# A change to a kernel

A Trainium2 kernel in raw Bass. Each change is traced through the code before it is run; then its result is given, and at the end why.

## The inputs

From the reference program:

~~~python
kernel_name = 'mk_gnn_preln_d2_gnn_r16_6123b6'
~~~

The reference program's inputs, by name, type and shape:

~~~text
x: float32 [3125, 256]
src: int32 [100000]
dst: int32 [100000]
edge_weight: float32 [100000]
L0_gnn_W1: float32 [256, 256]
L0_gnn_b1: float32 [256]
L0_gnn_g1: float32 [256]
L0_gnn_be1: float32 [256]
L0_gnn_W2: float32 [256, 256]
L0_gnn_b2: float32 [256]
L0_gnn_g2: float32 [256]
L0_gnn_be2: float32 [256]
L0_gnn_Wp: float32 [256, 256]
L0_gnn_bp: float32 [256]
L1_gnn_W1: float32 [256, 512]
L1_gnn_attn_l1: float32 [8, 64]
L1_gnn_attn_r1: float32 [8, 64]
L1_gnn_W2: float32 [512, 256]
L1_gnn_attn_l2: float32 [1, 256]
L1_gnn_attn_r2: float32 [1, 256]
~~~

## The kernel

This version passes the check below. Parts that the changes do not touch are left out, as marked.

~~~python
from contextlib import ExitStack
import concourse.bass as bass
from concourse import mybir
F32 = mybir.dt.float32
I32 = mybir.dt.int32
BF16 = mybir.dt.bfloat16
F8 = mybir.dt.float8e4
ALU = mybir.AluOpType
ACT = mybir.ActivationFunctionType
AX = mybir.AxisListType.X
P = 128
N = 3125
NB = 25
NP = NB * P
LAST = N - (NB - 1) * P
E = 100000
CH = 256
NC = 391
EP = NC * CH
J = EP // P
JH = J // 2
EH = P * JH
NS = E // CH + NB
N1 = EP // P
NG = (J + 15) // 16
GW = 20 * P
D = 256
BIG = 1.0e30
EPS = 1e-5
SPLIT = 13
GRP = 5
NR = 10
W1 = 520
OT = {8: 3, 1: 4}
WIN = 4
S = 1568
SB = 16
NSL = 13
SL0 = 8
SW = NSL * P
RB = 3
NPAIR = 392
NHEX = 49
HX = NB * 64
WC = NB * WIN
W2 = 2 * WC
SG = 2
DG = 6
STEPS = DG * NB
PC = 5 * 512
NPC = 3
R2 = 8
TB = 8
SMALL = 64
class Steps:
    def __init__(self, sem):
        self.sem, self.n, self.at = sem, 0, {}
    def inc(self, name=None):
        self.n += 1
        if name is not None:
            self.at[name] = self.n
        return self.sem, 1
    def last(self):
        return self.sem, self.n
    def __call__(self, *name):
        return self.sem, self.at[name if len(name) > 1 else name[0]]
def schedule(*stages):
    for i in range(NB + max(lag for lag, _ in stages)):
        for lag, name in sorted(stages, key=lambda st: -st[0]):
            if 0 <= i - lag < NB:
                yield name, i - lag
ORDER = [NB - 1] + list(range(NB - 1))
PLACE = {b: o for o, b in enumerate(ORDER)}
BEGIN = []
# ... lines 75 to 77 left out
def chain(*stages):
    at = {}
    for t in range(BEGIN[-1] + max(lag for lag, _ in stages) + 1):
        at[t] = [(name, t - lag) for lag, name in sorted(stages, key=lambda st: -st[0])]
        at[t] = [(name, BEGIN.index(t0)) for name, t0 in at[t] if t0 in BEGIN]
    return at
# ... lines 84 to 86 left out
TAILED = PLACE[4 * (DG - 1)]
HEADS2 = list(schedule((0, "elu"), (1, "elu2"), (2, "turn"), (4, "product"), (6, "keep")))
TURN = {}
# ... lines 90 to 98 left out
FETCHED = range(20, 24)
GROUPS = {8: [g_ for g_ in range(NG) if g_ not in FETCHED], 1: list(range(NG))}
OWN = [g_ for g_ in range(NG) if g_ % 5 in (1, 3)][:NB - 6]
SRC_AT = {g_: i_ + 2 for i_, g_ in enumerate(OWN)}
# ... lines 103 to 105 left out
ARG_AHEAD, OUT_BEHIND = 2, 6
ROWS2 = [6, 0, 1, 2, 3, 4, 5]
NTH2 = {k_: i_ + 1 for i_, k_ in enumerate(ROWS2)}
def blocks_of(k):
    return range(4 * k, min(4 * k + 4, NB))
JOBS = {0: ["zer"], 1: ["bits", "border"], 5: ["kidx"], 60: ["border sources"], 45: ["pas"], 75: ["counts"], 77: ["plan"],
# ... lines 112 to 127 left out
PREP = {}
# ... lines 129 to 132 left out
def program(nc, x, src, dst, ew, w1, b1, g1, be1, w2, b2, g2, be2, wp, bp,
            gw1, al1, ar1, gw2, al2, ar2, out):
    ctx = ExitStack()
    with ctx:
        def sb(name, shape, dt=F32):
            return ctx.enter_context(nc.sbuf_tensor(name, shape, dt))
        def sem(name):
            return ctx.enter_context(nc.semaphore(name))
        def dram(name, shape, dt=F32):
            return nc.dram_tensor(name, shape, dt).ap()
# ... lines 143 to 193 left out
        exb = sb("exb", [P, 8, 16])
# ... lines 195 to 215 left out
        ps = ctx.enter_context(nc.psum_tensor("ps", [P, 8 * 512], F32))
        def bank(i):
            return ps[:, 512 * i:512 * (i + 1)]
# ... lines 219 to 222 left out
        def bc(ap, shape):
            return ap.to_broadcast(shape)
        def col(ap, w):
            return bc(ap.rearrange("p (k o) -> p k o", o=1), [P, ap.shape[1], w])
        def every(ap, n):
            return bc(ap.rearrange("p (o d) -> p o d", o=1), [P, n, ap.shape[1]])
        a1f = a1[:, :, :].rearrange("p b n -> p (b n)")
        exps_ps = bank(7)[:, 0:128].rearrange("p (q w) -> p q w", q=8)
# ... lines 231 to 237 left out
        last = a3[0:1, 5500:5500 + 3 * P].bitcast(I32)
# ... lines 239 to 286 left out
        acc1 = a0[:, :]
# ... lines 288 to 311 left out
        def ysl(slot, K=2):
            return yt[:, :, :].rearrange("p u n -> p (u n)")[:, P * K * slot:P * K * (slot + 1)]
# ... lines 314 to 331 left out
        ex_in = [sem(f"ex_in{q}") for q in range(8)]
# ... lines 333 to 345 left out
        head_oh, head_mm, head_add, head_mul, head_ex = (sem(n) for n in ("head_oh", "head_mm", "head_add", "head_mul", "head_ex"))
        act_elu, act_heads2 = sem("act_elu"), sem("act_heads2")
        pool_clear, pool_own = sem("pool_clear"), sem("pool_own")
        el_out, el_in = sem("el_out"), sem("el_in")
        act_own = sem("act_own")
        V = Steps(sem("vector_step"))
        NCONST = 17
        NACC = [3 if i == 0 else 2 for i in range(DG)]
        def acc_count(number, i):
            return (number - 1) * sum(NACC) + sum(NACC[:i])
        SCALED = {}
# ... lines 357 to 361 left out
        def block_of(e, regs, s, table):
            if s % 4 == 0:
                k = s // P
                e.load(regs, table[k:k + 1, s % P:s % P + 4])
            return e.snap(regs[s % 4], min_val=0, max_val=NB - 1)
        def vector(e):
            regs = [e.alloc_register(f"vb{i}") for i in range(4)]
            def plan(sh, n, top, o, ci, name):
# ... lines 370 to 385 left out
                e.wait_ge(*V.last())
                e.tensor_scalar(cs, cs, float(top - 1), None, ALU.min).then_inc(*V.inc())
                e.wait_ge(*V.last())
                e.tensor_copy(smalli[:, ci:ci + n], cs).then_inc(*V.inc(name))
            def fold(g, at, k, i, n, c, H):
                e.wait_ge(*V.last())
                e.tensor_tensor(ftmp[:, 0:n], g[:, k, 0:n], at[:, i, :], ALU.mult).then_inc(*V.inc())
                e.wait_ge(*V.last())
                e.tensor_reduce(g[:, k, c:c + H], ftmp[:, 0:n].rearrange("p (h d) -> p h d", h=H), AX, ALU.add).then_inc(*V.inc())
            def stats(b, ap, name):
                e.bn_stats(stat[:, b, :], ap).then_inc(*V.inc())
                e.wait_ge(*V.last())
                e.bn_aggr(mv[:, b, :], stat[:, b, :]).then_inc(*V.inc(name))
# ... lines 399 to 443 left out
            e.wait_ge(*V.last())
            e.scalar_tensor_tensor(out=vs, in0=vs, scalar=float(W2), in1=bkf, op0=ALU.mult, op1=ALU.add).then_inc(*V.inc("slot numbers"))
            e.wait_ge(pe_prep, PREP["regs"])
            e.tensor_copy(at_tab[:, :], bank(4)[0:NSL, 0:P]).then_inc(*V.inc())
# ... lines 448 to 483 left out
            def by_slot(t, s0, w):
                return bc(t[:, s0:s0 + SB].rearrange("p (g o s) -> p g o s", g=SB // SG, o=1), [P, SB // SG, w, SG])
            def by_column(w):
                return bc(iox[:, 0:w, :].rearrange("p (o d) s -> p o d s", o=1), [P, SB // SG, w, SG])
# ... lines 488 to 499 left out
            def job(name):
# ... lines 501 to 558 left out
                elif kind == "neg":
# ... lines 560 to 567 left out
                    else:
                        e.wait_ge(*V.last())
                        e.tensor_reduce(acol[:, 0:2], negh[:, :].rearrange("p (u n) -> p u n", u=2), AX, ALU.min).then_inc(*V.inc())
                        e.tensor_reduce(acol[:, 2:4], negt[:, :].rearrange("p (u n) -> p u n", u=2), AX, ALU.min).then_inc(*V.inc("least"))
                        for c in (0, JH):
                            e.tensor_tensor_scan(firstm[:, c:c + JH], negh[:, c:c + JH], negh[:, c:c + JH], 0.0, ALU.add, ALU.min).then_inc(*V.inc())
                            e.tensor_tensor_scan(lastm[:, c:c + JH][:, ::-1], negt[:, c:c + JH][:, ::-1], negt[:, c:c + JH][:, ::-1], 0.0,
                                                 ALU.add, ALU.min).then_inc(*V.inc("row ends"))
                elif kind == "pas":
                    e.wait_ge(pe_prep, PREP["pas"])
# ... lines 578 to 661 left out
            def own_rows(number, t):
                i, hi = divmod(t, NB)
                if not 0 <= hi - 4 * i < 4:
                    return
                q = DG * 5 * (number - 1) + t // 5
                x = 2 * (hi - 4 * i)
                d = piece[q % NPC].rearrange("p (x n) -> p x n", x=8)[:, x:x + 2, 64 * (hi % 5):64 * (hi % 5 + 1)]
                e.wait_ge(piece_in[q % NPC], 16 * (q // NPC + 1))
                e.tensor_tensor(d, d, ident[:, :].rearrange("p (x n) -> p x n", x=2), ALU.add).then_inc(*V.inc(("own rows", number, t)))
# ... lines 671 to 703 left out
            def one_hots(g):
                u = g % 2
                e.wait_ge(ob_in[u], 80 * (g // 2 + 1))
                if g >= 2:
                    e.wait_ge(oo_out[u], 16 * (g // 2))
                e.tensor_scalar(obo[:, u, 0:16 * P], obb[:, u, 0:16 * P], pidx[:, :], None, ALU.is_equal, saturate=False).then_inc(*V.inc())
                e.tensor_scalar(obo[:, u, 16 * P:GW], obb[:, u, 16 * P:GW], kidx[:, :], None, ALU.not_equal, saturate=False).then_inc(*V.inc(("one hots", g)))
            def own_blocks():
                nb = small[:, 0:400].bitcast(BF16).rearrange("p (t h b) -> p t h b", t=4, h=8)
                e.tensor_scalar(nb, bc(ident[:, 0:100].rearrange("p (t o b) -> p t o b", t=4, o=1), [P, 4, 8, NB]),
                                -BIG, None, ALU.mult).then_inc(*V.inc())
# ... lines 715 to 725 left out
            def sweep(o, xx, f, h, init, back=False, c0=0, c1=JH, name=None):
                st = -1 if back else 1
                e.tensor_tensor_scan(o[:, c0:c1, h][:, ::st], f[:, c0:c1][:, ::st], xx[:, c0:c1, h][:, ::st], init, ALU.add, ALU.max).then_inc(*V.inc(name))
            half = lambda t, u: t[:, JH * u:JH * (u + 1)]
            def tables(H, el_sb, r):
                W = H * NB
# ... lines 732 to 742 left out
            def found(H, i, to):
                W = H * NB
                per, stride = LOOK[H]
                g, q, m, _ = LOOKUPS[H][i]
                pp = pbig[i % 3 if H == 1 else RING["look", i][0]][:, 0:per * stride].rearrange("p (t w) -> p t w", w=stride)
                e.wait_ge(pe_look, LOOK0[H] + i + 1)
                e.tensor_reduce(to, pp[:, 0:m, 0:W].rearrange("p t (h d) -> p t h d", d=NB), AX, ALU.max).then_inc(*V.inc(("found", H, i)))
            heads = lambda t: t.rearrange("p (j h) -> p j h", h=8)
            def border():
                t = a0[:, 9800:10000].rearrange("p (h b) -> p h b", h=8)
                e.tensor_tensor(t, elr[:, :, 0:8].rearrange("p b h -> p h b"), bc(bsrc[:, :].rearrange("p (o b) -> p o b", o=1), [P, 8, NB]),
                                ALU.add).then_inc(*V.inc())
                e.wait_ge(*V.last())
                e.tensor_reduce(bcol[:, :], t, AX, ALU.max).then_inc(*V.inc("border col"))
# ... lines 757 to 803 left out
            def largest(u, pause, s=0):
                fv, o = heads(fvs), (elv, ers[1])[u]
                e.wait_ge(*V.last())
                for h in range(8):
                    sweep(fv, fv, half(negt, u), h, -BIG, True)
                    yield
                V.at["max col", u] = V.n
                MARK["max col", u] = SLOT[0]
                yield from pause()
                e.wait_ge(pe_carry, PEC["max", u])
                for w in range(2):
                    rev = slice(None, None, -1 if w else 1)
                    to = ctm[:, 2 * u + w, 0:P] if w else ctm[:, 2 * u, 1:P + 1]
                    init = -BIG if u == w else ctm[:, 2, 0:1] if u else ctm[:, 1, P:P + 1]
                    e.tensor_tensor_scan(to[:, rev], pas[:, w, P * u:P * (u + 1)][:, rev], mp[0][0:8, P * w:P * (w + 1)][:, rev], init,
                                         ALU.add, ALU.max).then_inc(*V.inc(("max ct", u)))
                MARK["max ct", u] = SLOT[0]
                yield from pause()
                e.wait_ge(pe_carry, PEC["max in", u])
                e.tensor_copy(cin[:, 2 + 2 * u:4 + 2 * u, :], mp[0][:, 256:272].rearrange("p (w h) -> p w h", w=2)).then_inc(*V.inc(("cin", u)))
                e.wait_ge(*V.last())
                for m, w in ((firstm, 0), (lastm, 1)):
                    for h in range(8):
                        e.scalar_tensor_tensor(out=fv[:, :, h], in0=half(m, u), scalar=cin[:, 2 + 2 * u + w, h:h + 1], in1=fv[:, :, h],
                                               op0=ALU.add, op1=ALU.max).then_inc(*V.inc())
                        yield
                    e.wait_ge(*V.last())
                hf = JH * 4
                for i, (xx, y) in enumerate(((0, hf), (hf, JH * 8))):
                    e.tensor_tensor(fvs[:, xx:y], o[:, xx:y], fvs[:, xx:y], ALU.subtract).then_inc(*V.inc(("less max", u, i)))
                    yield
                MARK["less max", u] = SLOT[0]
            def first_half():
                tables(8, elr[:, :, 0:8], a0[:, 9600:9800].rearrange("p (h b) -> p h b", h=8))
                border()
                def pause():
                    i0 = SLOT[0]
                    while SLOT[0] < i0 + 3:
                        yield
                def beside():
                    yield from er_sweeps(pause)
                    for c0, c1 in ((0, 148), (148, 292)):
                        while found_a[0] < c1:
                            yield
                        yield from leaky(0, c0, c1)
                found_a = [0]
                steps = beside()
                for i in range(LOOKS_A):
                    g, q, m, _ = LOOKUPS[8][i]
                    j0 = 16 * g + q
                    if j0 + m <= JH:
                        found(8, i, heads(elv)[:, j0:j0 + m, :])
                    else:
                        for _ in steps:
                            pass
                        found(8, i, small[:, 400:432].rearrange("p (t h) -> p t h", h=8))
                        e.wait_ge(*V.last())
                        n = JH - j0
                        e.tensor_copy(elv[:, 8 * j0:8 * JH], small[:, 400:400 + 8 * n]).then_inc(*V.inc())
                        e.tensor_tensor(ers[1][:, 0:8 * (m - n)], ers[1][:, 0:8 * (m - n)], small[:, 400 + 8 * n:400 + 8 * m], ALU.add).then_inc(*V.inc())
                    found_a[0] = j0 + m
                    SLOT[0] = i
                    if i >= ER_AT:
                        next(steps, None)
                e.wait_ge(el_in, 16 * 16 * len(FETCHED))
                for _ in leaky(0, 292, JH):
                    pass
                for _ in largest(0, lambda: ()):
                    pass
                e.wait_ge(*V.last())
                e.memset(acc1[:, 0:3136], 0.0).then_inc(*V.inc("acc clear"))
            found_to = [0]
            def found_b(i):
                g, q, m, _ = LOOKUPS[8][i]
                n = (i - LOOKS_A) % 4
                t = foundb[(i - LOOKS_A) // 4 % 2]
                found(8, i, t[:, 32 * n:32 * n + 8 * m].rearrange("p (t h) -> p t h", h=8))
                if n == 3 or i == len(LOOKUPS[8]) - 1:
                    to = 16 * g + q + m - JH
                    w = 32 * n + 8 * m
                    o = ers[1][:, 8 * to - w:8 * to]
                    e.wait_ge(*V.last())
                    e.tensor_tensor(o, o, t[:, 0:w], ALU.add).then_inc(*V.inc())
                    found_to[0] = to
            def second_half():
                def pause():
                    s0 = SLOT[0]
                    while SLOT[0] < s0 + 2:
                        yield
                for c0, c1 in ((0, 132), (132, 264), (264, JH)):
                    while found_to[0] < c1:
                        yield
                    if c0 == 0:
                        e.wait_ge(exs_out, 32)
                    yield from leaky(1, c0, c1)
                yield from largest(1, pause)
            def source_block(g):
                m = min(16, J - 16 * g)
                e.tensor_tensor(ohh2[SRC_AT[g]][:, 0:m, :], every(iotab[:, 0:NB], m), col(hib2[:, 16 * g:16 * g + m], NB), ALU.is_equal).then_inc(*V.inc())
            def attention2():
                e.memset(mxn, 0.0).then_inc(*V.inc("mxn clear"))
                e.tensor_scalar(els[:, 0, :], elr[:, :, 0], 0.8, None, ALU.mult).then_inc(*V.inc())
                e.tensor_scalar(els[:, 1, :], elr[:, :, 0], 0.2, None, ALU.mult).then_inc(*V.inc("el parts"))
# ... lines 907 to 909 left out
                for g in range(NG):
                    m = min(16, J - 16 * g)
                    if g + 1 < NG and g + 1 not in OWN:
                        source_block(g + 1)
                    e.wait_ge(pe_look, LOOK0[1] + g + 1)
# ... lines 915 to 932 left out
                def node_rows(k):
                    e.wait_ge(mxn_in[k], 16 * len(blocks_of(k)))
                    c = slice(4 * k, min(4 * k + 4, NB))
                    er = elr[:, c, 1]
                    e.tensor_tensor(mxn[:, c], mxn[:, c], er, ALU.add).then_inc(*V.inc())
                    e.wait_ge(*V.last())
                    e.scalar_tensor_tensor(out=mxn[:, c], in0=mxn[:, c], scalar=0.2, in1=mxn[:, c], op0=ALU.mult, op1=ALU.max).then_inc(*V.inc())
                    e.wait_ge(*V.last())
                    e.tensor_tensor(rn[:, 0, c], er, mxn[:, c], ALU.subtract).then_inc(*V.inc())
                    e.scalar_tensor_tensor(out=rn[:, 1, c], in0=er, scalar=0.2, in1=mxn[:, c], op0=ALU.mult, op1=ALU.subtract).then_inc(*V.inc(("node rows", k)))
                def node_row(k):
                    w = min(512, NP - 512 * k)
                    e.wait_ge(rows2_mm, 2 * NTH2[k])
                    e.tensor_copy(rows_d[1][:, 512 * k:512 * k + w], bank(4 * (k % 2) + 1)[:, 0:w]).then_inc(*V.inc(("row of nodes", k)))
                def argument(t):
                    i, hi = TILES2[t]
                    c0, w = (512 * i, 512) if i >= 0 else (512 * DG, SMALL)
                    if t >= R2:
                        e.wait_ge(coef_mm, t - R2 + 1)
                    if hi == 0:
                        e.wait_ge(act_rows, NTH2[i % 7])
                        e.wait_ge(*V("row of nodes", i % 7))
                    e.scalar_tensor_tensor(out=coef[t % R2][:, 0:w], in0=rows_d[0][:, c0:c0 + w], scalar=els[:, 0, hi:hi + 1],
                                           in1=rows_d[1][:, c0:c0 + w], op0=ALU.add, op1=ALU.max).then_inc(*V.inc(("argument", t)))
                def coefficient(t):
# ... lines 958 to 963 left out
                    else:
# ... lines 965 to 968 left out
                        m = mpiece[q % NPC].rearrange("p (x n) -> p x n", x=8)[:, :, 64 * (hi % 5):64 * (hi % 5 + 1)]
                    e.scalar_tensor_tensor(out=o, in0=o, scalar=2.0, in1=m, op0=ALU.min, op1=ALU.mult).then_inc(*V.inc(("coefficient", t)))
                def output(i):
                    u = 4 * (i % 2)
                    b0, n, p = (4 * i, 4, P) if i >= 0 else (NB - 1, 1, SMALL)
                    acc = ps[0:p, 512 * u:512 * (u + n)].rearrange("p (j w) -> p j w", j=n)
                    e.wait_ge(coef_mm, NB * (i + 2))
                    e.tensor_scalar(deg[0:p, b0:b0 + n], acc[:, :, D], 1e-30, None, ALU.max).then_inc(*V.inc())
                    e.wait_ge(*V.last())
                    e.reciprocal(deg[0:p, b0:b0 + n], deg[0:p, b0:b0 + n]).then_inc(*V.inc())
                    e.wait_ge(*V.last())
                    for j in range(n):
                        b = b0 + j
                        e.scalar_tensor_tensor(out=xres[0:p, b, :], in0=acc[:, j, 0:D], scalar=deg[0:p, b:b + 1], in1=xres[0:p, b, :],
                                               op0=ALU.mult, op1=ALU.add).then_inc(*V.inc(("out", i)))
                node_rows(6)
                node_row(6)
                for t in range(len(TILES2) + ARG_AHEAD):
                    if t < len(TILES2):
                        argument(t)
                        i, hi = TILES2[t]
                        if hi == 8 and i + 1 < DG:
                            node_rows(i + 1)
                        elif hi == 16 and i + 1 < DG:
                            node_row(i + 1)
                    if t >= ARG_AHEAD:
                        coefficient(t - ARG_AHEAD)
                        i, hi = TILES2[t - ARG_AHEAD]
                        if i >= 0 and hi == OUT_BEHIND:
                            output(i - 1)
                output(DG - 1)
            e.wait_ge(*V.last())
            first_half()
            for i in AFTER[-1]:
                found_b(i)
            steps = second_half()
            e.wait_ge(*V.last())
            e.wait_ge(pool_clear, 2)
            def add_heads(s):
                e.wait_ge(head_mm, s + 1)
                if s:
                    e.wait_ge(head_add, s)
                else:
                    e.wait_ge(*V("acc clear"))
                b = block_of(e, regs, s, br)
                d = acc1[:, bass.ds(b * W1, W1)].rearrange("p (u w) -> p u w", u=2)
                e.tensor_tensor(d, d, pbig[RING["slot", s][0]].rearrange("p (u w) -> p u w", u=2)[:, :, 0:260], ALU.add).then_inc(head_add, 1)
            for s in range(NS):
                r = s % NR
                e.wait_ge(gh_in[r], 32 * (s // NR + 1))
                if s % 4 == 0:
                    n = min(4, NS - s)
                    for i in range(n):
                        e.wait_ge(ex_in[(s + i) % 8], 16 * (s // 8 + 1))
                    e.tensor_copy(exps_ps[:, s % 8:s % 8 + n, :], exb[:, s % 8:s % 8 + n, :]).then_inc(head_ex, 1)
                    e.wait_ge(head_ex, s // 4 + 1)
                bv = hpair[r].rearrange("p (h d) -> p h d", h=16)
                e.tensor_tensor(bv, bv, col(exps_ps[:, s % 8, :], 65), ALU.mult).then_inc(head_mul, 1)
                if s >= 2:
                    add_heads(s - 2)
                    for i in AFTER.get(s - 2, ()):
                        found_b(i)
                SLOT[0] = s
                for _ in range(2 if s < max(AFTER) else 4):
                    next(steps, None)
            add_heads(NS - 2)
            add_heads(NS - 1)
            e.wait_ge(head_add, NS)
            e.tensor_scalar(den[:, :, :], a13[:, :, :, 64], 1e-30, None, ALU.max).then_inc(*V.inc())
            e.wait_ge(*V.last())
            e.reciprocal(den[:, :, :], den[:, :, :]).then_inc(*V.inc())
            e.wait_ge(*V.last())
            for name, b in HEADS2:
                u = 2 * (b % 4)
                blk = a13[:, b, :, 0:64]
                o, xx = (etmp[:, u + i, :].rearrange("p (h d) -> p h d", h=8) for i in range(2))
                if name == "elu" and b == 6:
                    e.wait_ge(src2_in, 48)
                    e.tensor_scalar(src2, src2, 7, None, ALU.arith_shift_right).then_inc(*V.inc())
# ... lines 1048 to 1050 left out
                if name == "elu":
# ... lines 1052 to 1054 left out
                    e.wait_ge(*V.last())
                    e.tensor_scalar(o, blk, 0.0, None, ALU.min).then_inc(*V.inc(("elu", b)))
                    if b >= 6 and b - 6 < len(OWN):
                        source_block(OWN[b - 6])
                elif name == "elu2":
# ... lines 1060 to 1063 left out
        LOOK = {8: (4, 256), 1: (16, 32)}
        LOOKUPS = {}
        for H, groups in GROUPS.items():
            LOOKUPS[H] = []
            for g in groups:
                jn = min(16, J - 16 * g)
                for q in range(0, jn, LOOK[H][0]):
                    LOOKUPS[H].append((g, q, min(LOOK[H][0], jn - q), q + LOOK[H][0] >= jn))
        LOOK0 = {8: 0, 1: len(LOOKUPS[8])}
        SEAT = {H: {g_: k_ for k_, g_ in enumerate(groups)} for H, groups in GROUPS.items()}
        LOOKS_A = sum(16 * g + q < JH for g, q, _, _ in LOOKUPS[8])
        ER_AT = 6
        AFTER = {}
        for i_ in range(LOOKS_A, len(LOOKUPS[8])):
            AFTER.setdefault(-1 if i_ < LOOKS_A + 9 else int((i_ - LOOKS_A - 9) * 1.85), []).append(i_)
        uses = [("look", i_) for i_ in range(LOOKS_A)] + [("look", i_) for i_ in AFTER[-1]]
        for s_ in range(NS):
            uses += [("slot", s_)] + [("look", i_) for i_ in AFTER.get(s_, ())]
        RING = {use: (n_ % 3, uses[n_ - 3] if n_ >= 3 else None) for n_, use in enumerate(uses)}
        MARK, SLOT = {}, [-1]
        PEC = {name_: n_ + 1 for n_, name_ in enumerate(["er", "er in", ("max", 0), ("max in", 0), ("max", 1), ("max in", 1), "max2", "max2 in"])}
        def scalar(e):
# ... lines 1086 to 1090 left out
            for k in range(1, NSL, 2):
                e.activation(junk_a[:, 0:N1], pbig[2][:, 0:N1], ACT.Sign, bias=sioh[:, k:k + 1], scale=-1.0, accum_out=sgn[:, k:k + 1]).then_inc(*own.inc())
                e.wait_ge(*own.last())
                e.activation(smalli[:, k:k + 1], sgn[:, k:k + 1], ACT.Copy, bias=N1 / 2, scale=0.5).then_inc(act_chunks, 1)
                e.activation(small[:, 128 + k:129 + k], sgn[:, k:k + 1], ACT.Copy, bias=N1 / 2, scale=0.5).then_inc(act_chunks, 1)
            e.wait_ge(x_in[0], 16)
            for b in range(NB):
                if b == 12:
                    e.wait_ge(x_in[1], 32)
                e.wait_ge(*own.last())
                e.activation(junk_a[:, 0:D], xres[:, b, :], ACT.Copy, accum_out=mv[:, b, 0:1]).then_inc(*own.inc())
            e.wait_ge(*own.last())
            e.activation(nmu[:, :], mv[:, :, 0], ACT.Copy, scale=-1.0 / D).then_inc(act_stat, 1)
            e.wait_ge(act_stat, 1)
            for b in range(NB):
# ... lines 1106 to 1108 left out
            for n in range(1, 12, 2):
                kk, i = divmod(n, 3)
                w = min(512, S - 512 * kk)
                e.wait_ge(pe_prep, PREP["slot table", n])
                e.activation((t_lo, t_code, t_w)[i][:, 512 * kk:512 * kk + w], bank((5 + n) % 8)[:, 0:w], ACT.Copy).then_inc(act_table, 1)
            for b in range(NB):
                if b % GRP == 0:
# ... lines 1116 to 1120 left out
            for p in range(NPAIR):
                if p % 4 == 0:
                    e.load(ereg, at_end[p // P:p // P + 1, p % P:p % P + 4])
                u, w = p // 8 % 2, p % 8
                if p % 8 == 0 and p >= 16:
                    e.wait_ge(at_out[u], 32 * (p // 16))
                pair = bank(p % 8)[:, 0:2 * W2].rearrange("p (w n) -> p w n", w=2)
                o = stage[:, u, :, :].rearrange("p k (h v) -> p k h v", h=NB)[:, :, :, 8 * w:8 * w + 8].rearrange("p k h (w d) -> p w (k h) d", w=2)
                e.reg_alu(ends, ereg[p % 4], 1, ALU.max)
                e.wait_ge(slot_done, ends)
                e.activation(o, pair.rearrange("p w (h d) -> p w h d", h=2 * NB), ACT.Copy).then_inc(window_out, 1)
                e.wait_ge(window_out, p + 1)
                e.activation(pair, bc(mzero[:, :].rearrange("p (a b) -> p a b", a=1), [P, 2, W2]), ACT.Copy).then_inc(window_free, 1)
            def copy_turned(stage_, name, b, y, shift, src_bank):
                n = TURN[stage_, name, b]
                e.wait_ge(pe_turn, n + 1)
                e.activation(y, src_bank[:, 0:y.shape[1]], ACT.Copy, bias=shift).then_inc(act_y, 1)
            for number, steps in ((1, CONV1), (2, CONV2)):
                for t in range(max(steps) + 1):
                    if t % NB == 0 and 0 < t <= STEPS:
                        i = t // NB - 1
                        done = acc_count(number, i)
                        for f in range(2):
                            if f == 0 and (i or number == 2):
                                e.wait_ge(pe_product, NB * (number - 1) + (1 + 4 * i if i else 0))
                            e.wait_ge(acc_done, done + f + 1)
                            e.activation(yt[:, f, :], bank(2 * (i % 2) + f), ACT.Copy).then_inc(act_acc, 1)
                        if i == 0:
                            e.wait_ge(acc_done, done + 3)
                            e.wait_ge(*V("ys pad"))
                            e.activation(ys[:, :, 0:SMALL], bank(4 if number == 1 else 7)[:, 0:2 * SMALL].rearrange("p (f d) -> p f d", f=2),
                                         ACT.Copy).then_inc(act_acc, 1)
                    for name, o in steps[t]:
                        b = ORDER[o]
                        if name == "gelu":
                            e.wait_ge(*V("h", number, o))
                            if number == 2 and o >= TB:
                                e.wait_ge(pe_turn, TURN[2, "turn_f", o - TB] + 1)
                            e.activation(x2[:, b, :] if number == 1 else temp[:, o % TB, :], hb[:, o % 4, :], ACT.Gelu).then_inc(act_gelu, 1)
# ... lines 1160 to 1171 left out
                        elif name == "keep":
                            u = o % 4
                            e.wait_ge(pe_features, o + 1)
                            if o >= 4:
                                e.wait_ge(st_out[u], 16 * (o // 4))
                            elif o == 0:
                                e.wait_ge(*V("stage ones"))
                            e.activation(staged[:, u, :].rearrange("p (h w) -> p h w", w=65)[:, :, 0:64],
                                         bank(7).rearrange("p (h w) -> p h w", w=64), ACT.Copy).then_inc(act_keep, 1)
                    if number == 1:
                        for name in JOBS.get(t, ()):
                            if name[0] == "count":
                                if name[1] == 0:
                                    e.wait_ge(*V("thresholds"))
                                for b in (SPLIT + 2 * name[1], SPLIT + 2 * name[1] + 1):
                                    if b > SPLIT:
                                        e.wait_ge(counts_act, b - SPLIT)
                                    e.activation(junk_act, dst_n[:, :], ACT.Sign, bias=small[:, 32 + b:33 + b], scale=-1.0,
                                                 accum_out=small[:, 64 + b:65 + b]).then_inc(counts_act, 1)
            def exps(u):
                hf = JH * 4
                for i, (xx, y) in enumerate(((0, hf), (hf, JH * 8))):
                    e.wait_ge(*V("less max", u, i))
                    e.activation(fvs[:, xx:y], fvs[:, xx:y], ACT.Exp).then_inc(act_exp, 1)
            exps(0)
            for s in range(NS):
                so = s % 4
                for k in range(2):
                    if s >= 4:
                        e.wait_ge(head_mm, s - 3)
                    elif s == 0 and k == 0:
                        e.wait_ge(*V("slots2"))
                    if s or k:
                        e.wait_ge(head_oh, 2 * s + k)
                    e.activation(oht[:, k, :], iota[:, :], ACT.Abs, bias=ndl[:, k, s:s + 1]).then_inc(*own.inc())
                    e.wait_ge(*own.last())
                    e.activation(oh[:, so, k, :], oht[:, k, :], ACT.Relu, bias=1.0, scale=-1.0).then_inc(head_oh, 1)
                if s == MARK["less max", 1] + 4:
                    exps(1)
            for name, b in HEADS2:
                if name == "elu":
                    u = 2 * (b % 4)
                    e.wait_ge(*V("elu", b))
                    e.activation(etmp[:, u + 1, :], etmp[:, u, :], ACT.Exp).then_inc(act_elu, 1)
                elif name == "turn":
                    if b >= 2:
                        e.wait_ge(pe_heads2, b - 1)
                    copy_turned(3, name, b, ysl(b % 2, 4), -1.0, tp[b % 2])
                elif name == "keep":
                    pb = bank(PB3[b % 4])
                    e.wait_ge(pe_heads2, b + 1)
                    e.activation(feat2[:, b, 0:D], pb[:, 0:D], ACT.Copy).then_inc(act_heads2, 1)
                    e.activation(elr[:, b, 0:2], pb[:, D:D + 2], ACT.Copy).then_inc(act_heads2, 1)
            def node_row(k):
                w = min(512, NP - 512 * k)
                e.wait_ge(rows2_mm, 2 * NTH2[k] - 1)
                e.activation(rows_d[0][:, 512 * k:512 * k + w], bank(4 * (k % 2))[:, 0:w], ACT.Copy).then_inc(act_rows, 1)
            node_row(6)
            for t, (i, hi) in enumerate(TILES2):
                if hi == 16 and i + 1 < DG:
                    node_row(i + 1)
                c = coef[t % R2][:, 0:512 if i >= 0 else SMALL]
                e.wait_ge(*V("argument", t))
                e.activation(c, c, ACT.Exp, bias=els[:, 1, hi:hi + 1]).then_inc(act_coef, 1)
        def tensor(e):
            def multiply(o, y, K, ws, c0, c1, done):
                for k in range(K):
                    t = e.matmul(o, y[:, P * k:P * (k + 1)], ws[:, k, c0:c1], start=(k == 0), stop=(k == K - 1))
                if done is not None:
                    t.then_inc(done, 1)
# ... lines 1242 to 1246 left out
            vs, pf = small[:, 144:144 + NSL], small[:, 176:176 + NSL]
            e.wait_ge(*V("slot numbers"))
            e.transpose(bank(4)[0:NSL, 0:P], vs, ident[:, :])
            e.transpose(bank(4)[0:NSL, P:2 * P], pf, ident[:, :])
            e.transpose(bank(4)[0:4, 2 * P:3 * P], small[:, 192:196], ident[:, :]).then_inc(pe_prep, 1)
            for n in range(12):
# ... lines 1253 to 1260 left out
                elif n == 7:
                    e.wait_ge(*V("slot codes", 1))
                if n >= 8 and n % 2:
                    e.wait_ge(act_table, (n - 8) // 2 + 1)
                elif n >= 8:
                    e.wait_ge(*V("slot table", n - 8))
                for k in range(4 * kk, min(4 * kk + 4, NSL)):
                    f = (s_lo[:, P * k:P * (k + 1)], s_code[:, P * k:P * (k + 1)], srowf[:, k, 2 * P:3 * P])[i]
                    t = e.transpose(bank((5 + n) % 8)[:, P * (k - 4 * kk):P * (k - 4 * kk + 1)], f, ident[:, :])
# ... lines 1270 to 1302 left out
            def turn(stage_, name, b, inp, K, to):
                for k in range(K):
                    t = e.transpose(to[:, P * k:P * (k + 1)], inp[:, P * k:P * (k + 1)], ident[:, :])
                t.then_inc(pe_turn, 1)
            def dense(number, t):
                i, hi = divmod(t, NB)
                X = (a1, x2)[number - 1]
# ... lines 1310 to 1314 left out
                if hi % 5 == 0:
                    e.wait_ge(piece_in[q % NPC], 16 * (q // NPC + 1))
                if hi == 0 and i >= 2:
                    e.wait_ge(act_acc, acc_count(number, i - 1))
                if number == 2 and i == 0:
                    e.wait_ge(act_gelu, PLACE[hi] + 1)
                a = piece[q % NPC].rearrange("p (x n) -> p x n", x=8)[:, :, 64 * (hi % 5):64 * (hi % 5 + 1)]
# ... lines 1322 to 1436 left out
            def look(H, i):
                W = H * NB
# ... lines 1439 to 1459 left out
            def carry(u):
                e.wait_ge(V.sem, V.at["max col", u])
                for w in range(2):
                    t = e.transpose(mp[0][0:8, P * w:P * (w + 1)], heads(fvs)[:, 0 if w else JH - 1, :], ident[:, :])
                t.then_inc(pe_carry, 1)
            def carry_in(u):
                e.wait_ge(*V("max ct", u))
                for w in range(2):
                    c = ctm[:, 2 * u + w, 1:P + 1] if w else ctm[:, 2 * u, 0:P]
                    t = e.transpose(mp[0][:, 256 + 8 * w:264 + 8 * w], c, ident[0:8, 0:8])
                t.then_inc(pe_carry, 1)
# ... lines 1471 to 1500 left out
                def rows_of_nodes(k):
                    e.wait_ge(*V("node rows", k))
                    for i in range(2):
                        for j in blocks_of(k):
                            m = e.matmul(bank(4 * (k % 2) + i)[:, P * (j - 4 * k):P * (j - 4 * k + 1)], bc(rn[:, i, j:j + 1], [P, P]), ident[:, :],
                                         start=True, stop=True)
                        m.then_inc(rows2_mm, 1)
# ... lines 1508 to 1522 left out
            for s in range(NS):
                r, so = s % NR, s % 4
                b, before = RING["slot", s]
                e.wait_ge(head_oh, 2 * s + 2)
                e.wait_ge(head_mul, s + 1)
                e.wait_ge(*(V("found", 8, before[1]) if before[0] == "look" else (head_add, before[1] + 1)))
                for u in range(2):
# ... lines 1530 to 1537 left out
                if s == MARK["max ct", 1]:
                    carry_in(1)
            e.wait_ge(head_add, NS)
            for name, b in HEADS2:
                if name == "turn":
# ... lines 1543 to 1552 left out
        def gpsimd(e):
# ... lines 1554 to 1580 left out
            def scale(b, mark, n=1):
                r, m, q = (t[:, b:b + n] for t in (rstd, nmu, nmr))
                e.wait_ge(*mark)
                e.tensor_scalar(r, mv[:, b:b + n, 1], EPS, None, ALU.add).then_inc(*own.inc())
                e.tensor_scalar(m, mv[:, b:b + n, 0], -1.0, None, ALU.mult).then_inc(*own.inc())
                e.wait_ge(*own.last())
                e.tensor_tensor(r, r, bc(mhalf[:, :], [P, n]), ALU.pow).then_inc(*own.inc())
                e.wait_ge(*own.last())
                e.tensor_tensor(q, m, r, ALU.mult).then_inc(scaled, 1)
# ... lines 1590 to 1619 left out
                        e.indirect_dma_start(out=h_d, out_offset=bass.IndirectOffsetOnAxis(ap=sidx[:, ORDER[o]:ORDER[o] + 1], axis=0),
                                             in_=elr[:, ORDER[o], 8:16], in_offset=None, bounds_check=EP - 1, oob_is_err=False).then_inc(sc_out, 16)
            e.wait_ge(*V("look", 8))
            for u in range(4):
                e.wait_ge(st_out[u], 16 * len(range(u, NB, 4)))
            def gather_heads(s):
                r = s % NR
                if s >= NR:
                    e.wait_ge(head_mm, s - NR + 1)
                for k in range(2):
                    e.indirect_dma_start(out=hrows[2 * r + k], out_offset=None, in_=t2,
                                         in_offset=bass.IndirectOffsetOnAxis(ap=srci[:, k, s:s + 1], axis=0)).then_inc(gh_in[r], 16)
            e.wait_ge(el_out, 16 * NB)
            e.wait_ge(*V("fetched sources"))
            for n in range(16 * len(FETCHED)):
                c = 16 * FETCHED[0] + n
                e.indirect_dma_start(out=elv[:, 8 * c:8 * c + 8], out_offset=None, in_=el_d,
                                     in_offset=bass.IndirectOffsetOnAxis(ap=src_f[:, n:n + 1], axis=0)).then_inc(el_in, 16)
            e.wait_ge(*V("found", 8, 40))
            for s in range(NR):
                gather_heads(s)
            e.memset(acc1[:, 3136:6400], 0.0).then_inc(pool_clear, 1)
            e.wait_ge(*V("leaky", 0))
            e.memset(acc1[:, 6400:], 0.0).then_inc(pool_clear, 1)
            for s in range(NR, NS):
                gather_heads(s)
            e.wait_ge(mx_out, 16)
            e.wait_ge(*V("mxn clear"))
            for n, k in enumerate(ROWS2):
                if n >= 2:
                    e.wait_ge(*V("row of nodes", ROWS2[n - 1]))
                for b in blocks_of(k):
                    e.indirect_dma_start(out=mxn[:, b:b + 1], out_offset=None, in_=mx_d, in_offset=bass.IndirectOffsetOnAxis(ap=sidx[:, b:b + 1], axis=0),
                                         bounds_check=EP - 1, oob_is_err=False).then_inc(mxn_in[k], 16)
        def sync(e):
            chunk_regs = [e.alloc_register(f"sc{i}") for i in range(4)]
            def natural(t, d, done):
                for at, p0, pn, c, n in ((0, 0, P, 0, JH), (EH, 0, P - 1, JH, JH), (EH + (P - 1) * JH, P - 1, 1, JH, E - EH - (P - 1) * JH)):
                    e.dma_start(t[p0:p0 + pn, c:c + n], d[at:at + pn * n].rearrange("(p n) -> p n", n=n)).then_inc(done, 16)
            def halves(d):
                return d.rearrange("(u p n) -> p u n", u=2, n=JH)
            def columns(t):
                return t.rearrange("p (u n) -> p u n", u=2)
            half, full = 12, E // P
            e.wait_ge(*V("drow pad"))
            e.dma_start(drow[:, 0:full], dst[0:full * P].rearrange("(c k) -> c k", k=P)[:, P - 1:P].rearrange("c o -> o c"),
                        allow_slow_non_contiguous=True).then_inc(drow_in, 16)
            for i, d in enumerate((src, dst, ew)):
                o = tab_d if i < 2 else tab_d.bitcast(F32)
# ... lines 1669 to 1697 left out
            def piece_done(q):
                i, k = divmod(q, 5)
                return (piece_free, 4 * i + k + 1) if k < 4 else (acc_done, acc_count(1 + i // DG, i % DG) + 2)
            def piece_load(q):
                i, k = divmod(q % (DG * 5), 5)
                if q >= NPC:
                    e.wait_ge(*piece_done(q - NPC))
                e.dma_start(piece[q % NPC].rearrange("p (x n) -> p x n", x=8),
                            at_d[8 * i:8 * (i + 1), :, 320 * k:320 * (k + 1)].rearrange("x p n -> p x n")).then_inc(piece_in[q % NPC], 16)
# ... lines 1707 to 1718 left out
            for t in range(STEPS):
                if t % 5 == 0 and t:
                    piece_load(t // 5 - 1 + NPC)
                if t == 3:
# ... lines 1723 to 1745 left out
            def one_hots_in(g):
                u = g % 2
                if g >= 2:
                    e.wait_ge(*V("one hots", g - 2))
                e.dma_start(obb[:, u, 0:16 * P], trlo_d[16 * g:16 * g + 16, :].rearrange("j e -> (j e)").rearrange(
                    "(o n) -> o n", o=1).to_broadcast([P, 16 * P])).then_inc(ob_in[u], 16)
                for t in range(4):
                    e.dma_start(obb[25 * t:25 * t + 25, u, 16 * P:GW].rearrange("k (q e) -> k q e", e=P),
                                trhi_d[16 * g + t:16 * g + 16:4, :].rearrange("(o q) e -> o q e", o=1).to_broadcast([25, 4, P])).then_inc(ob_in[u], 16)
            def one_hots_back(H, k):
                n, g = OT[H], GROUPS[H][k]
                if k >= n:
                    e.wait_ge(pe_look, LOOK0[H] + LAST_OF[H][k - n] + 1)
                w = GW if H == 8 else 16 * P
                e.dma_start(ots[H][k % n][:, 0:w], ot_d[:, GW * g:GW * g + w]).then_inc(ot_in[H][k % n], 16)
            LAST_OF = {H: [i for i, (_, _, _, end) in enumerate(LOOKUPS[H]) if end] for H in (8, 1)}
# ... lines 1762 to 1785 left out
            AHEAD = max(k for k, i in enumerate(LAST_OF[8]) if i <= AFTER[-1][-1]) + OT[8]
# ... lines 1787 to 1791 left out
            def numerators(u):
                exd = ex_d.rearrange("c p f -> (c p f)")[EH * 8 * u:EH * 8 * (u + 1)].rearrange("(p n) -> p n", p=P)
                hf = JH * 4
                for i, (xx, y) in enumerate(((0, hf), (hf, JH * 8))):
                    e.wait_ge(act_exp, 2 * u + i + 1)
                    e.dma_start(exd[:, xx:y], fvs[:, xx:y]).then_inc(exs_out, 16)
# ... lines 1798 to 1808 left out
            for s in range(NS):
                q = s % 8
                if s >= 8 and s % 4 == 0:
                    e.wait_ge(head_ex, s // 4 - 1)
                if s % 4 == 0:
                    e.load(chunk_regs, cr[s // P:s // P + 1, s % P:s % P + 4])
# ... lines 1815 to 1820 left out
                c = e.snap(chunk_regs[s % 4], min_val=0, max_val=NC - 1)
                e.dma_start(exb[:, q, :], ex_d[bass.ds(c, 1), :, :].rearrange("o p f -> (o p) f")).then_inc(ex_in[q], 16)
            natural(src2, src, src2_in)
            for u in range(4):
                e.wait_ge(st_out[u], 16 * len(range(u, NB, 4)))
            e.dma_start(msmall, mt_d[NHEX - 1, :, :]).then_inc(msmall_in, 16)
            def mpiece_load(q):
                i, k = divmod(q, 5)
                if q >= NPC:
                    e.wait_ge(*V("coefficient", NB * (i + 1) + 5 * k + 4 - 5 * NPC))
                e.dma_start(mpiece[q % NPC].rearrange("p (x n) -> p x n", x=8),
                            mt_d[8 * i:8 * (i + 1), :, 320 * k:320 * (k + 1)].rearrange("x p n -> p x n")).then_inc(mpiece_in[q % NPC], 16)
            e.wait_ge(head_mm, NS)
            for g in range(3):
                one_hots_back(1, g)
# ... lines 1836 to 1842 left out
            def outputs(i):
                e.wait_ge(*V("out", i))
                if i < 0:
                    e.dma_start(out[(NB - 1) * P:N, :], xres[0:LAST, NB - 1, :]).then_inc(out_done, 16)
                else:
                    e.dma_start(out[512 * i:512 * (i + 1), :].rearrange("(b p) n -> p b n", p=P), xres[:, 4 * i:4 * i + 4, :]).then_inc(out_done, 16)
# ... lines 1849 to 1860 left out
_INS = ["x", "src", "dst", "edge_weight", "L0_gnn_W1", "L0_gnn_b1", "L0_gnn_g1", "L0_gnn_be1", "L0_gnn_W2", "L0_gnn_b2",
        "L0_gnn_g2", "L0_gnn_be2", "L0_gnn_Wp", "L0_gnn_bp", "L1_gnn_W1", "L1_gnn_attn_l1", "L1_gnn_attn_r1", "L1_gnn_W2",
        "L1_gnn_attn_l2", "L1_gnn_attn_r2"]
_OUTS = [((N, D), "float32")]
def kernel(**inputs):
# ... lines 1866 to 1871 left out
    for name in _INS:
        a = _np.ascontiguousarray(inputs[name])
        arrays[f"in_{name}_dram"] = a
        args.append(nc.dram_tensor(f"in_{name}_dram", a.shape, _mybir.dt.from_np(a.dtype), kind="ExternalInput").ap())
    for i, (shape, dtype) in enumerate(_OUTS):
        dt = _mybir.dt.from_np(_np.dtype(dtype))
        args.append(nc.dram_tensor(f"out_{i}_dram", shape, dt, kind="ExternalOutput").ap())
# ... lines 1879 to 1883 left out
~~~

## The check

Each version is built for the chip and then run in the instruction-level simulator with its race detector on. The run must end, and the outputs must be finite and agree with the reference within bounds. A version can fail by a data race, a semaphore race, a deadlock, NaN or inf, wrong values, a read of memory that it has not written, or a refusal by the build. The simulator fills memory that was never written with NaN and refuses most reads of bytes that still belong to an earlier tile. The race detector takes semaphore waits and drains, with what follows from them, as order. Queue order serves between TensorE's matmuls and transposes, except in the row-tile case below; on another engine it does not order a compute instruction's write after an earlier compute instruction's read, whatever the distance. It also counts as data races, when nothing orders them, two engines on one PSUM bank and 32-partition quadrant, reads included; two matmuls from different row tiles of one tiling mode into one bank and quadrant; and two Pool instructions in which different Q7 cores both read or both write the same 16 partitions, the cores being counted from each operand's start partition. A wait on an engine's compute instruction covers its earlier compute instructions. Most reads of SBUF or PSUM bytes last written under another tensor's name are refused, padding included.

## Change 1, to the kernel above

~~~diff
--- before.py
+++ after.py
@@ -870,8 +870,6 @@
                     pass
                 for _ in largest(0, lambda: ()):
                     pass
-                e.wait_ge(*V.last())
-                e.memset(acc1[:, 0:3136], 0.0).then_inc(*V.inc("acc clear"))
             found_to = [0]
             def found_b(i):
                 g, q, m, _ = LOOKUPS[8][i]
@@ -1003,13 +1001,12 @@
                 found_b(i)
             steps = second_half()
             e.wait_ge(*V.last())
-            e.wait_ge(pool_clear, 2)
             def add_heads(s):
                 e.wait_ge(head_mm, s + 1)
                 if s:
                     e.wait_ge(head_add, s)
                 else:
-                    e.wait_ge(*V("acc clear"))
+                    e.wait_ge(pool_clear, 3)
                 b = block_of(e, regs, s, br)
                 d = acc1[:, bass.ds(b * W1, W1)].rearrange("p (u w) -> p u w", u=2)
                 e.tensor_tensor(d, d, pbig[RING["slot", s][0]].rearrange("p (u w) -> p u w", u=2)[:, :, 0:260], ALU.add).then_inc(head_add, 1)
@@ -1017,10 +1014,6 @@
                 r = s % NR
                 e.wait_ge(gh_in[r], 32 * (s // NR + 1))
                 if s % 4 == 0:
-                    n = min(4, NS - s)
-                    for i in range(n):
-                        e.wait_ge(ex_in[(s + i) % 8], 16 * (s // 8 + 1))
-                    e.tensor_copy(exps_ps[:, s % 8:s % 8 + n, :], exb[:, s % 8:s % 8 + n, :]).then_inc(head_ex, 1)
                     e.wait_ge(head_ex, s // 4 + 1)
                 bv = hpair[r].rearrange("p (h d) -> p h d", h=16)
                 e.tensor_tensor(bv, bv, col(exps_ps[:, s % 8, :], 65), ALU.mult).then_inc(head_mul, 1)
@@ -1193,6 +1186,13 @@
                 for i, (xx, y) in enumerate(((0, hf), (hf, JH * 8))):
                     e.wait_ge(*V("less max", u, i))
                     e.activation(fvs[:, xx:y], fvs[:, xx:y], ACT.Exp).then_inc(act_exp, 1)
+            def numbers(s):
+                n = min(4, NS - s)
+                if s >= 8:
+                    e.wait_ge(head_mul, s - 4)
+                for i in range(n):
+                    e.wait_ge(ex_in[(s + i) % 8], 16 * (s // 8 + 1))
+                e.activation(exps_ps[:, s % 8:s % 8 + n, :], exb[:, s % 8:s % 8 + n, :], ACT.Copy).then_inc(head_ex, 1)
             exps(0)
             for s in range(NS):
                 so = s % 4
@@ -1206,6 +1206,10 @@
                     e.activation(oht[:, k, :], iota[:, :], ACT.Abs, bias=ndl[:, k, s:s + 1]).then_inc(*own.inc())
                     e.wait_ge(*own.last())
                     e.activation(oh[:, so, k, :], oht[:, k, :], ACT.Relu, bias=1.0, scale=-1.0).then_inc(head_oh, 1)
+                if s % 4 == 3 and s + 1 < NS:
+                    if s == 3:
+                        numbers(0)
+                    numbers(s + 1)
                 if s == MARK["less max", 1] + 4:
                     exps(1)
             for name, b in HEADS2:
@@ -1641,6 +1645,8 @@
             e.memset(acc1[:, 3136:6400], 0.0).then_inc(pool_clear, 1)
             e.wait_ge(*V("leaky", 0))
             e.memset(acc1[:, 6400:], 0.0).then_inc(pool_clear, 1)
+            e.wait_ge(*V("less max", 0, 1))
+            e.memset(acc1[:, 0:3136], 0.0).then_inc(pool_clear, 1)
             for s in range(NR, NS):
                 gather_heads(s)
             e.wait_ge(mx_out, 16)
~~~

### Trace

1. The hunks in order.
 - `first_half`: the Vector clear of `acc1[:, 0:3136]` and its step "acc clear" go.
 - Vector main: `e.wait_ge(pool_clear, 2)` goes. `add_heads(0)` now waits for `pool_clear` 3.
 - Slot loop on Vector: the `ex_in` waits and the `tensor_copy` from `exb` to `exps_ps` go. The wait on `head_ex` stays.
 - ScalarE: a new `numbers(s)` waits for `head_mul` and `ex_in`, then copies `exb` to `exps_ps` and increments `head_ex`.
 - ScalarE slot loop: `numbers(0)` and `numbers(4)` are called at s=3, then `numbers(s + 1)` at 7, 11, and so on.
 - Pool: a third clear, of `acc1[:, 0:3136]`, after "less max" (0, 1), increments `pool_clear`.

2. The moved clear. Does Pool overwrite bytes still in use? The Vector memset followed a wait on the last Vector step of `largest(0, ...)`. That last step is the `tensor_tensor` marked `("less max", u, i)` with u=0, i=1, the step Pool now waits for. A wait on it covers the earlier Vector instructions. The `el_in` transfers into `elv` were awaited by Vector before `leaky(0, 292, JH)`, so they are ordered through it as well. ScalarE reads `fvs` in `exps(0)` only after that same mark, and the old clear had no wait on `act_exp` either. The declarations of `fvs` and `elv` are left out, but the order offered to the clear is the same as before. Closed on the printed lines.

3. Does anything need the clear sooner? `acc1` is first read-modified in `add_heads(0)`, reached at s=2. It waits for `pool_clear` 3. The three Pool memsets each add 1, so 3 means that all of columns 0 to 12999 are zeroed. The removed wait for 2 stood before `add_heads`. Between it and s=2 Vector runs `hpair` multiplies and the steps of `second_half`, whose printed lines write `fvs`, `ctm`, `cin` and `ers[1]`, not `acc1`. Whether a left-out line also names "acc clear" cannot be seen. No printed line does.

4. Could Pool's new wait cause a deadlock? `less max` (0, 1) is issued inside `first_half`, before the slot loop. It depends on `pe_carry`, which does not need gathers 10 and later. The first ten gathers are issued before the clears. Vector at s=2 needs `pool_clear` 3, which needs nothing from the slots. No cycle.

5. Counts of `head_ex`. NS = 390 + 25 = 415. `numbers` runs for 0, then for 4, 8, ..., 412, at s = 3, 7, ..., 411. That is 104 increments. Vector waits for s // 4 + 1, from 1 at s=0 to 104 at s=412. The last call has n = min(4, 3) = 3, slots 4 to 6. The counts agree.

6. Does the ScalarE order hang? ScalarE issues one-hots 0 to 3 without waiting for `head_mm`, then `numbers(0)`, which needs `ex_in[0..3]` at 16. Those loads need `act_exp` from `exps(0)`, issued earlier on ScalarE. `numbers(4)` needs `ex_in[4..7]` at 16, loaded without a `head_ex` wait. At s=4 ScalarE waits for `head_mm` 1, which needs `head_mul` 1, which needs `head_ex` 1: already given. The load for slot 8 waits for `head_ex` 1 and `numbers(8)` waits for `ex_in[0]` at 32 and `head_mul` 4. At s=7 the one-hot wait is `head_mm` 4, which already implies `head_mul` 4. This runs on.

7. `exps(1)` follows slot `MARK["less max", 1] + 4`, while `numbers` runs one to four slots ahead of the multiplies. Could a chunk of the second half be demanded before `exps(1)`? Chunks from about 195 on need it, so slots from about 195 up. The last lookup in `AFTER` falls near slot 164, and `second_half` ends some slots later at four steps a slot. The margin looks sufficient, but the sync lines that gate the loads are left out, so the point stays slightly open.

8. Operands. The ScalarE copy reads `exb` in SBUF, [128, 4, 16] fp32, and writes 64 fp32 per partition in PSUM. The Trainium skill's PSUM page allows ScalarE to write 4-byte types there. Legal.

9. The bank itself. `exps_ps = bank(7)[:, 0:128]`, eight slots of 16 columns, 512 bytes: all slots share one 2 KiB bank on all four quadrants. Formerly Vector both wrote and read it, so no pair of engines met there. Now ScalarE writes it and Vector reads it through `col(exps_ps[:, s % 8, :], 65)` in the multiply. Is every write ordered against every read of the bank, not only of the slot?

10. First trip. `numbers(0)` completes and `head_ex` becomes 1. Vector's multiply for s=0 waits for `head_ex` 1 and then reads bank 7. The next ScalarE instruction is `numbers(4)`: s=4 is below 8, so it does not wait for `head_mul`, only for `ex_in[4..7]`, which come from DMAs that do not depend on the multiplies. It writes columns 64 to 127 of bank 7. Nothing orders it after multiplies 0 to 3, and those need only `head_ex` 1. The two engines are unordered on one bank and quadrant.

11. Middle trip. `numbers(8)` waits for `head_mul` 4, so multiplies 0 to 3, the readers of slots 0 to 3, are done. Multiplies 4 to 7 need only `head_ex` 2, given by `numbers(4)`. They read slots 4 to 7 while `numbers(8)` writes slots 0 to 3. `head_mul` 4 protects the words but not the bank. Last trip: `numbers(412)` waits for `head_mul` 408, while multiplies 408 to 411 remain unordered with it.

12. Do disjoint columns save it? The skill's PSUM page states that two engines on one bank and quadrant collide whatever the address, with disjoint columns measured as colliding too. The race detector counts the pair, reads included. Every group of four slots shows this pair, on any schedule, because no semaphore path exists.

13. Weighing. The moved clear, the counts and the semaphore chain hold. The ScalarE copy into bank 7 beside Vector's multiplies is unordered from `numbers(4)` onward. The forecast is a data race in the form of a PSUM bank conflict between ScalarE's write and Vector's read, met at the first slots.

Verdict before the run: it fails with a data race (chance of passing: 4 in 100).

### Result

The version failed with a data race.

~~~text
PsumBankConflict: PSUM bank conflict (core 0): Activation WRITE(ps) and the earlier DVE READ(ps) both use PSUM bank 7, partitions 0-31, and nothing orders them: the earlier instruction is DVE instruction #1317 and engine Activation is only synchronized with DVE instructions through #1306.
Prior Instruction I-2484 : DVE TensorTensor wait:S[gh_in2]>=32 out=[dt.float32@a3_set+2080:[[6400, 128], [1, 1040]]] in=[dt.float32@a3_set+2080:[[6400, 128], [1, 1040]], dt.float32@ps_set+3616:[[4096, 128], [1, 16], [0, 65]]] op=AluOpType.mult  update:S[head_mul]++1
Current Instruction I-12536 : ACT Activation wait:S[ex_in7]>=16 out=[dt.float32@ps_set+3648:[[4096, 128], [1, 64]]] in=[dt.float32@exb_set+64:[[128, 128], [1, 64]], 0, 1, 0] func=ActivationFunctionType.Copy  update:S[head_ex]++1
~~~

## Trying a fix

Step 10 found this fault: the ACT write at `ps_set+3648` is `numbers(4)`, unordered after the DVE multiply of slot 2 reading `ps_set+3616`. Repair: `numbers(s)` must wait for `head_mul` s, covering steps 11's cases, and be called later so that wait stays reachable and loads are not demanded early.

~~~diff
--- before.py
+++ after.py
@@ -1189,6 +1189,6 @@
             def numbers(s):
                 n = min(4, NS - s)
-                if s >= 8:
-                    e.wait_ge(head_mul, s - 4)
+                if s:
+                    e.wait_ge(head_mul, s)
                 for i in range(n):
                     e.wait_ge(ex_in[(s + i) % 8], 16 * (s // 8 + 1))
@@ -1207,8 +1207,6 @@
                     e.wait_ge(*own.last())
                     e.activation(oh[:, so, k, :], oht[:, k, :], ACT.Relu, bias=1.0, scale=-1.0).then_inc(head_oh, 1)
-                if s % 4 == 3 and s + 1 < NS:
-                    if s == 3:
-                        numbers(0)
-                    numbers(s + 1)
+                if s % 4 == 3 or s == NS - 1:
+                    numbers(s - s % 4)
                 if s == MARK["less max", 1] + 4:
                     exps(1)
~~~

Each copy now follows all multiplies before its group, and `head_ex` holds back those of its group, so bank 7 alternates between the engines. Calls at 3, 7, ..., 411 and 414 keep 104 increments. `numbers(s)` follows one-hots that already waited for `head_mm` s, so no cycle shows on printed lines. Left-out load gates and bank 7's earlier users remain the risk, with the moved clear behind them; a pass is likely. Chance of passing: 80 in 100.

The patched version passed the check.

The pass bears out the patch as a whole: each copy is ordered after the multiplies before its group and before those of its group, which removes the reported fault, though nothing was run on a chip. The wait for `head_mul` s gives that order at either place. At the new place the one-hots' wait for `head_mm` s already implies `head_mul` s for the copies from `numbers(4)` to `numbers(408)`, since TensorE waits for `head_mul` before the matmuls of each slot. There only `numbers(412)` needs the new wait, for multiply 411. "so that wait stays reachable" overstates the later call, since the printed lines show no cycle at the old place. No run tested either edit alone. "already waited for `head_mm` s" fails for `numbers(0)` and for `numbers(412)`, called after a wait for 411. Given up is copying a group ahead; multiplies now wait for one-hots through the group's last slot.

## Why change 1 failed

Two engines on one PSUM bank and 32-partition quadrant must be ordered, reads included and whatever the columns. The check states this and the Trainium skill's PSUM page agrees. Before the change Vector both wrote and read `exps_ps`, so no pair of engines met there. By the PSUM page a real overlap on a chip raises the collision error, and the reader mostly gets wrong data. Whether the two overlap in time there is not run.

The trace in hindsight. Steps 9 to 12 decided it and hold. Step 3 is false in a detail: "whose printed lines write `fvs`, `ctm`, `cin` and `ers[1]`". The printed lines of `largest(1, pause)` only read `ers[1]`; `found_b` writes it, and `leaky` is left out. Step 2 is false in a detail too: "ScalarE reads `fvs` in `exps(0)` only after that same mark". The first of the two activations in `exps(0)` waits only for `("less max", 0, 0)`, an earlier step; the order offered to the clear is unchanged by this. The counts of step 5 hold.

In step 7 the last key of `AFTER` recounts to 162, and its lookup is taken at s=164 because the loop reads `AFTER.get(s - 2, ())`, so its slot holds. The margin for copies made ahead stays unsettled, because the patched version calls `numbers` for a group only at that group's last slot. The pass keeps Pool's third clear and the wait for `pool_clear` 3, so what steps 2 to 4 conclude about the clear is settled for the simulator.

To carry over. When a PSUM write moves to another engine than the readers', check that every write is ordered against all reads of that bank and quadrant. A wait that only frees the slot being rewritten is not enough, and the first trips, where that wait is skipped, need their own check.
